# A change to a kernel

A Trainium2 kernel in raw Bass. Each change is traced through the code before it is run; then its result is given, and at the end why.

## The inputs

From the reference program:

~~~python
kernel_name = 'mk_decoder_postln_d1_seqx_r4_22a964'
~~~

The reference program's inputs, by name, type and shape:

~~~text
x: float32 [32, 256, 256]
ctx_1024: float32 [32, 120, 256]
L0_attn_latent_w: float32 [256, 72]
L0_attn_latent_b: float32 [72]
L0_attn_Wd_w: float32 [16, 256, 72]
L0_attn_Wd_b: float32 [16, 72]
L0_attn_out_w: float32 [1152, 256]
L0_attn_out_b: float32 [256]
L0_xattn_Wq: float32 [256, 16, 64]
L0_xattn_Wk: float32 [256, 16, 64]
L0_xattn_Wv: float32 [256, 16, 64]
L0_xattn_Wo: float32 [16, 64, 256]
L0_ffn_gate_w: float32 [16, 256]
L0_ffn_Wg: float32 [16, 512, 256]
L0_ffn_Wu: float32 [16, 512, 256]
L0_ffn_Wd: float32 [16, 256, 512]
L0_ffn_Ws_g: float32 [512, 256]
L0_ffn_Ws_u: float32 [512, 256]
L0_ffn_Ws_d: float32 [256, 512]
~~~

## The kernel

This version passes the check below. Parts that the changes do not touch are left out, as marked.

~~~python
from collections import namedtuple
from contextlib import ExitStack
import numpy as np
import concourse.bass as bass
from concourse import mybir
F32 = mybir.dt.float32
F32R = mybir.dt.float32r
U32 = mybir.dt.uint32
ALU = mybir.AluOpType
ACT = mybir.ActivationFunctionType
AXIS = mybir.AxisListType
P = 128
B, T, C = 32, 256, 256
H, L = 16, 72
S, DH = 120, 64
E, F = 16, 512
CAP = int(T * 2.0 / E)
KC = C // P
TT = T // P
NP = H // 2
SEQS = 4
BODY = SEQS * NP
BODIES = B // SEQS
# ... lines 24 to 27 left out
REST = 2 * L - P
AT = 96
GATHERS = B * CAP // P
N_W = 2 * KC * F + F // P * C
WD_PARTS = 4
# ... lines 33 to 47 left out
def upto(J, g, per=1, more=0):
    return J * (BODY * per) + (per * (g + 1) + more)
def upto_seq(J, b, per=1, more=0):
    return J * (SEQS * per) + (per * (b + 1) + more)
def upto_pair(J, pr, per=1, more=0):
    return J * (SEQS // 2 * per) + (per * (pr + 1) + more)
def upto_two(J, b, per=1, more=0):
# ... lines 55 to 61 left out
def two_exists(J, b):
    return not isinstance(J, int) or 0 <= 2 * J + b < B
# ... lines 64 to 71 stand in the diff
    pe.matmul(out, stat_hi, mov_hi, start=start, stop=False, skip_group_check=True)
    pe.matmul(out, stat_hi, mov_lo, start=False, stop=False, skip_group_check=True)
    return pe.matmul(out, stat_lo, mov_hi, start=False, stop=stop, skip_group_check=True)
def two(pe, out, stat_hi, stat_lo, mov_hi, mov_lo, start, stop):
    pe.matmul(out, stat_hi, mov_hi, start=start, stop=False, skip_group_check=True)
    rows = slice(0, AT + REST)
    return pe.matmul(out, stat_lo[rows], mov_lo[rows], start=False, stop=stop, skip_group_check=True)
Engines = namedtuple("Engines", "sync gpsimd tensor scalar vector")
class Alloc:
    def __init__(self, nc, ctx, tag, owner=None):
        self.nc, self.ctx, self.tag, self.sems = nc, ctx, tag, [] if owner is None else owner.sems
        if owner is None:
            ctx.callback(self.clear)
    def sb(self, name, shape, dt=F32):
        return self.ctx.enter_context(self.nc.sbuf_tensor(f"{self.tag}_{name}", shape, dt))
    def split(self, name, shape):
        return self.sb(name + "_hi", shape, F32R), self.sb(name + "_lo", shape, F32R)
    def sem(self, name):
        self.sems.append(self.nc.alloc_semaphore(name=f"{self.tag}_{name}"))
        return self.sems[-1]
    def clear(self):
        self.nc.clear_and_free_semaphores(self.sems)
        self.nc.all_engine_barrier()
# ... lines 95 to 100 stand in the diff
GROUP = 2 * NP
GROUPS = B // 2
def upto_slot(J, g, per=1, more=0):
    return J * (SA_BODY * per) + (per * (g + 1) + more)
def upto_group(J, c, per=1, more=0):
    return J * (SA_GROUPS * per) + (per * (c + 1) + more)
def upto_row(J, c, i, per=1, more=0):
    return J * (2 * SA_GROUPS * per) + (per * (2 * c + i + 1) + more)
def upto_tile(J, t, per=1, more=0):
# ... lines 110 to 112 left out
def group_exists(J, c):
    return not isinstance(J, int) or 0 <= SA_GROUPS * J + c < GROUPS
def pieces(j):
    out, row = [], j * P
    while row < (j + 1) * P:
        h, first = row // L, row % L
        end = min(L, first + (j + 1) * P - row)
        out.append((h, first, end, row - j * P))
        row += end - first
    return out
def moves(piece):
    _, first, end, _ = piece
    return 1 + (end > REST) + (first < REST)
TILE_MOVES = [sum(moves(piece) for piece in pieces(j)) for j in range(QT)]
def moved(J, t):
    later, t = divmod(t, SA_GROUPS * QT)
    own = [n for k, n in enumerate(TILE_MOVES * SA_GROUPS) if k % 2 == t % 2]
    return J * (16 * sum(own)) + 16 * (later * sum(own) + sum(own[:t // 2 + 1]))
CROSS = ("wv", "wk", "wq", "wo")
class CrossAhead:
    def __init__(self, al, first):
# ... lines 134 to 138 left out
        with ExitStack() as lent:
            self.w = {n: tuple(lent.enter_context(al.nc.sbuf_tensor(f"cross_{n}_{part}", self.shapes[n], F32R)) for part in ("hi", "lo"))
                      for n in CROSS}
            lent.enter_context(al.nc.sbuf_tensor("cross_between", [P, 2 * T], F32))
            self.raw = [lent.enter_context(al.nc.sbuf_tensor(f"cross_{n}_raw", [P, KC * H * DH], F32))[:] for n in CROSS[:-1]] + [wo_raw[:]]
        self.w_in = [al.sem(f"{n}_in") for n in CROSS]
        self.w_hi, self.w_lo = al.sem("w_hi"), al.sem("w_lo")
# ... lines 146 to 150 left out
def self_attention(nc, al, bank, ident, cross, d):
    x_hi, x_lo = al.split("xT", [P, 2, KC, 2, T])
    q_tile = al.sb("q_tile", [P, 2, 2, 2, T], F32R)
    q = al.sb("q", [P, RING, 2, 2, 2, T], F32R)
    kvT = al.sb("kvT", [P, 2, T])
    kvT_a, kvT_b = al.sb("kvT_a", [P, 2, 2, T], F32R), al.sb("kvT_b", [P, 2, 2, T], F32R)
    wd_hi, wd_lo = al.split("wd", [P, KC, H * L])
# ... lines 158 to 164 stand in the diff
    shift = al.sb("shift", [P, RING, 4])
    total = al.sb("total", [P, RING, 4])
    inverse = al.sb("inverse", [P, RING, 4])
# ... lines 168 to 175 stand in the diff
    y_hi, y_lo = al.split("y", [P, RING, 2, T])
# ... lines 177 to 179 left out
    al.sb("behind", [P, 2 * H * C - 4 * RING * T - 3 * 2 * TT * C])
    obias, half = al.sb("obias", [P, C]), al.sb("half", [P, TT])
# ... lines 182 to 189 stand in the diff
    wd_in = [al.sem(f"wd_in{n}") for n in range(WD_PARTS)]
    owhi_done, ow_done, obias_in = al.sem("owhi_done"), al.sem("ow_done"), al.sem("obias_in")
    ow_in = [al.sem(f"ow_in{n}") for n in range(2)]
# ... lines 193 to 199 stand in the diff
    ydup_done = al.sem("ydup_done")
    q_mm, qhi_done, qlo_done = al.sem("q_mm"), al.sem("qhi_done"), al.sem("qlo_done")
# ... lines 202 to 206 left out
        al.sem("st_done"), al.sem("mv_done"), al.sem("ve_done"), al.sem("rstd_done"), al.sem("x1_done"))
# ... lines 208 to 222 stand in the diff
    def ow_pair(p):
        cols, raw_cols = slice(2 * p * C, 2 * (p + 1) * C), slice(p % (NP // 2) * 2 * C, (p % (NP // 2) + 1) * 2 * C)
        return ow[:, :, cols], ow_raw[:, p // (NP // 2), :, raw_cols]
    def res_in_at(J, m):
        return RES_IN_FIRST if isinstance(J, int) and J == 0 and m < GROUP + RES_IN[0] else RES_IN
    def due(J, m, at):
        return [((m - at[i]) // GROUP, i) for i in range(2) if (m - at[i]) % GROUP == 0 and group_exists(J, (m - at[i]) // GROUP)]
    def sync(sp):
        def load_wd(n):
            sp.dma_start(wd_raw[:, :, wd_part(n)], d["wd"].rearrange("(k p) n -> p k n", p=P)[:, :, wd_part(n)]).then_inc(wd_in[n], 16)
# ... lines 233 to 235 left out
        def load_ow(n, a):
            part = slice(n * (H * C // 2), (n + 1) * (H * C // 2))
# ... lines 238 to 247 stand in the diff
        sp.dma_start(obias[:], d["obias"]).then_inc(obias_in, 16)
        sp.wait_ge(const, 8)
        def load_cross():
# ... lines 251 to 254 left out
            sp.wait_ge(q_mm, QT * GROUPS)
# ... lines 256 to 258 left out
        def slot(J, m):
            if isinstance(J, int) and J == SA_BODIES and m == 0:
# ... lines 261 to 273 stand in the diff
                        sp.dma_start(f32(q[L + at - REST:L + end - REST, r, hh, 0]),
                                     f32(q_tile[row + at - lo:row + n, t % 2, 0])).then_inc(landed, 16)
                    if lo < REST:
                        to = min(end, REST)
                        sp.dma_start(f32(q[AT + lo:AT + to, r, hh, 1]), f32(q_tile[row:row + to - lo, t % 2, 0])).then_inc(landed, 16)
            if u == X_NEXT and group_exists(J, c + 1):
# ... lines 280 to 294 left out
    def gpsimd(pool):
# ... lines 296 to 302 left out
        pool.affine_select(out=minus_low[:], in_=minus_low[:], compare_op=ALU.is_ge, fill=0.0, base=-L,
# ... lines 304 to 309 left out
        def split_x(J, c, i):
# ... lines 311 to 316 stand in the diff
                need_alone(pool, inv_done, upto_slot(J, g), spare_pool)
                for hh in range(2):
                    pool.tensor_scalar(prob[:, r, hh, 0:P], prob[:, r, hh, 0:P], inverse[:, r, 2 * hh:2 * hh + 1],
                                       1.0, ALU.mult, ALU.mult)
                    pool.tensor_scalar(prob[:, r, hh, P:3 * P], prob[:, r, hh, P:3 * P],
                                       inverse[:, r, 2 * hh + 1:2 * hh + 2], 1.0, ALU.mult, ALU.mult).then_inc(p_done, 1)
            g = m - PL
            if slot_exists(J, g):
# ... lines 325 to 327 left out
                pool.tensor_scalar(y_lo[AT:AT + REST, r], f32(y_hi[0:REST, r]), 1.0, 1.0, ALU.mult, ALU.mult).then_inc(ydup_done, 1)
# ... lines 329 to 339 left out
            for c, i in due(J, m, X1):
                need(pool, x1_out[i], upto_group(J, c - 1, 16))
                need_alone(pool, rstd_done, upto_row(J, c, i), spare_pool)
                for t in range(TT):
                    pool.tensor_scalar(x1[:, i, t], res[:, i, t], meanvar[:, i, t, 0:1], rstd[:, i, t:t + 1],
                                       ALU.subtract, ALU.mult).then_inc(x1_done, 1)
            for c, i in due(J, m, RES):
# ... lines 347 to 349 left out
                for t in range(TT):
                    pool.tensor_tensor(x_res[:, i, t], x_res[:, i, t], obias[:], ALU.add).then_inc(xres_done, 1)
                need(pool, xres_done, upto_row(J, c, i, TT))
            for c, i in due(J, m, RSTD):
                need(pool, ve_done, upto_row(J, c, i))
# ... lines 355 to 361 stand in the diff
            g = m - SL
            if slot_exists(J, g):
                c, p, i = g // GROUP, g % GROUP // 2, g % 2
                r, k = p % RING, c % 2
# ... lines 366 to 375 stand in the diff
                for hh in range(2):
                    need(pe, s_read, upto_slot(J, g - 1, 4, 2 * hh - 2))
                    for t in range(TT):
                        tk, keys = slice(t * P, t * P + P), slice(0, (t + 1) * P)
# ... lines 380 to 382 left out
            c, u = m // GROUP, m % GROUP
            if u == KV_MM and group_exists(J, c):
                need(pe, xlo_done, upto_row(J, c, 1))
                need(pe, qlo_done, upto_tile(J, c * QT - 1))
                for k in range(KC):
# ... lines 388 to 402 stand in the diff
                r, k, i = g % 2, g // GROUP % 2, g % 2
                if g % GROUP == 0:
                    need(pe, kv_done, upto_group(J, g // GROUP))
# ... lines 406 to 408 left out
                three(pe, out, kv_hi[:, k, i, 0], kv_lo[:, k, i, 0], pT_hi[:, r, :, 0:T], pT_lo[:, r, :, 0:T], True, False)
# ... lines 410 to 443 left out
    def scalar(act):
        def split_wd(n):
            act.wait_ge(wd_in[n], 16)
            act.activation(wd_hi[:, :, wd_part(n)], wd_raw[:, :, wd_part(n)], ACT.Copy).then_inc(w_hi, 1)
        def split_x(J, c, i):
            need(act, xT_in, upto_group(J, c, 32))
            need(act, q_mm, upto_tile(J, (c - 1) * QT - 1))
            act.activation(x_hi[:, c % 2, :, i], xT_raw[:, :, i], ACT.Copy).then_inc(xhi_done, 1)
        def split_cross(n, k):
            at = slice(k * H * DH, (k + 1) * H * DH)
            act.wait_ge(cross.w_in[n], 16)
            act.wait_ge(q_mm, QT * GROUPS)
            act.wait_ge(q_in[0], moved(0, GROUPS * QT - 2))
            act.wait_ge(q_in[1], moved(0, GROUPS * QT - 1))
# ... lines 458 to 469 stand in the diff
                need(act, kvT_mm, upto_group(J, c))
# ... lines 471 to 473 left out
                act.activation(kvT[:].rearrange("p i t -> p (i t)"), kv_bank(J, c)[:], ACT.Identity, bias=lbias[:, 0:1]).then_inc(kvT_done, 1)
# ... lines 475 to 485 stand in the diff
                r = g % RING
# ... lines 487 to 490 left out
                act.activation(y_hi[:, r].rearrange("l h t -> l (h t)"), PV[:], ACT.Copy).then_inc(yhi_done, 1)
            g = m - TL
            if slot_exists(J, g):
                r = g % 2
                for hh in range(2):
# ... lines 496 to 498 left out
                    act.activation(pT_hi[:, r, hh], TR[hh][:, 0:3 * P], ACT.Copy).then_inc(pThi_done, 1)
            if isinstance(J, int) and J == SA_BODIES and m in CROSS_SPLIT:
                split_cross(CROSS_SPLIT.index(m), 0)
            if u == KV_TR and group_exists(J, c):
                need(act, kv_tr, upto_group(J, c))
                need(act, pv_mm, upto_slot(J, (c - 1) * GROUP - 1))
                act.activation(kv_hi[:, c].rearrange("p i t l -> p (i t l)"), kv_bank(J, c)[:], ACT.Copy).then_inc(kvhi_done, 1)
            g = m - SL
            if slot_exists(J, g):
                r = g % RING
                for hh in range(2):
                    for t in range(TT):
                        n = 2 * hh + t
                        need(act, s_read, upto_slot(J, g, 4, n - 3))
                        cols = slice(0, P) if t == 0 else slice(P, 3 * P)
                        act.activation(prob[:, r, hh, cols], prob[:, r, hh, cols], ACT.Exp, bias=shift[:, r, n:n + 1],
# ... lines 515 to 522 stand in the diff
                act.activation(part, raw, ACT.Copy).then_inc(owhi_done, 1)
            if isinstance(J, int) and J == SA_BODIES and m in CROSS_SPLIT:
                split_cross(CROSS_SPLIT.index(m), 1)
        return slot
# ... lines 527 to 534 stand in the diff
            dve.wait_ge(cross.w_hi, KC * n + k + 1)
            dve.scalar_tensor_tensor(out=lo[:, at], in0=cross.raw[n][:, at], scalar=CROSS_SCALE if CROSS[n] == "wq" else 1.0,
                                     in1=f32(hi[:, at]), op0=ALU.mult, op1=ALU.subtract).then_inc(cross.w_lo, 1)
        def split_first_x(i):
            dve.wait_ge(xhi_done, i + 1)
            dve.tensor_tensor(x_lo[:, 0, :, i], xT_raw[:, :, i], f32(x_hi[:, 0, :, i]), ALU.subtract).then_inc(xlo_done, 1)
        split_first_x(0)
# ... lines 542 to 548 stand in the diff
            g = m - SL
# ... lines 550 to 556 stand in the diff
                    for t in range(TT):
                        n = 2 * hh + t
                        cols = slice(0, P) if t == 0 else slice(P, 3 * P)
                        dve.tensor_tensor_reduce(
                            out=prob[:, r, hh, cols], in0=SC[hh][:, t * T:t * T + (t + 1) * P],
                            in1=mask[:].rearrange("p a s -> p (a s)")[:, cols], scale=-SELF_SCALE, scalar=-MASKED,
                            op0=ALU.add, op1=ALU.min, accum_out=shift[:, r, n:n + 1]).then_inc(s_read, 1)
            g = m - IL
            if slot_exists(J, g):
                r = g % RING
# ... lines 567 to 576 stand in the diff
                need(dve, kvT_done, upto_group(J, c, 2))
                dve.scalar_tensor_tensor(out=kvT_a[:, c], in0=f32(kvT_a[:, c]), scalar=minus_low[:, 0:1], in1=kvT[:],
                                         op0=ALU.mult, op1=ALU.add).then_inc(kvTa_done, 1)
            g = m - PL
            if slot_exists(J, g):
                r = g % RING
                need(dve, yhi_done, upto_slot(J, g))
                dve.tensor_tensor(y_lo[0:AT, r].rearrange("l h t -> l (h t)"), PV[0:AT, :],
                                  f32(y_hi[0:AT, r].rearrange("l h t -> l (h t)")), ALU.subtract).then_inc(ylo_done, 1)
# ... lines 586 to 594 left out
            if u == KV_TR and group_exists(J, c):
                need(dve, kvhi_done, upto_group(J, c))
                dve.tensor_tensor(kv_lo[:, c].rearrange("p i t l -> p (i t l)"), kv_bank(J, c)[:],
                                  f32(kv_hi[:, c].rearrange("p i t l -> p (i t l)")), ALU.subtract).then_inc(kv_done, 1)
            last = isinstance(J, int) and J == SA_BODIES
            for c, i in due(J, m, (READ[0], READ[0]) if last else READ):
                need(dve, o_mm, upto_slot(J, c * GROUP + LAST + i))
                need(dve, xres_done, upto_row(J, c, i, TT))
                dve.tensor_tensor(res[:, i].rearrange("p t c -> p (t c)"), O[i][:, 0:TT * C],
                                  x_res[:, i].rearrange("p t c -> p (t c)"), ALU.add).then_inc(o_read, 1)
            for c, i in due(J, m, STATS):
# ... lines 606 to 608 left out
                need_alone(dve, st_done, upto_row(J, c, i, TT), spare_dve)
                for t in range(TT):
# ... lines 611 to 618 stand in the diff
                dve.scalar_tensor_tensor(out=part, in0=f32(part), scalar=minus_low[:, 0:1], in1=raw,
                                         op0=ALU.mult, op1=ALU.add).then_inc(ow_done, 1)
            if isinstance(J, int) and J == SA_BODIES and m in CROSS_SPLIT:
                split_cross(CROSS_SPLIT.index(m), 1)
        return slot
    done = {"const": Later(const, 8), "xT_in": Later(xT_in, 32 * GROUPS), "res_in": [Later(res_in[i], 16 * GROUPS) for i in range(2)],
            "kvT_mm": Later(kvT_mm, GROUPS), "kv_tr": Later(kv_tr, GROUPS), "q_mm": Later(q_mm, QT * GROUPS), "s_mm": Later(s_mm, 2 * B * NP),
# ... lines 626 to 631 left out
def cross_attention(nc, al, bank, ident, weight_of, token_of, first, cross, d):
# ... lines 633 to 664 left out
    XT, M, QK, SC, TR, CX, O = *bank[0:3], bank[3:5], *bank[5:8]
# ... lines 666 to 680 left out
    q_mm, qhi_done, qlo_done = al.sem("q_mm"), al.sem("qhi_done"), al.sem("qlo_done")
# ... lines 682 to 693 left out
    QL, SL, IL, TL, CL, OL = 2, 4, 5, 6, 8, 10
# ... lines 695 to 701 left out
    WEIGHTS = WG, WU, WD
    first.pool_lo, first.pool_lo_at = first_done, SEQS
# ... lines 704 to 708 left out
    def sync(sp):
        def slot(J, m):
            if isinstance(J, int) and J == BODIES and m == 0:
                sp.wait_ge(v_mm, 2 * B)
                sp.wait_ge(k_mm, B // 2 * NP)
                load_expert(sp, first.raw[:], first.loaded, d, 0)
            if isinstance(J, int) and J == BODIES and m == W1_IN:
                sp.wait_ge(q_mm, B * NP)
                load_expert(sp, first.next_raw[:], first.next_loaded, d, 1)
            if m % NP == 0:
                i = m // NP
                pr = i // 2
                if isinstance(J, int) and J == 0 and i == 0:
                    sp.wait_ge(cross.o_mm, B * NP)
                    sp.dma_start(gate_raw[:], d["gate"].rearrange("(k p) e -> p k e", p=P)).then_inc(gate_in, 16)
                if isinstance(J, int) and J == 0 and i == 2:
                    for k in range(2):
                        sp.wait_ge(cross.x1_out[k], 16 * GROUPS)
                if i % 2 == 0 and seq_exists(J, i) and not (isinstance(J, int) and J == 0 and i == 0):
                    need(sp, clo_done, upto_pair(J, pr - 1))
                    for k in range(2):
                        sp.dma_start(cT_raw[:, :, k], d["ctxT"][J * SEQS + (i + k)].rearrange("(k p) s -> p k s", p=P)).then_inc(c_in, 16)
                if seq_exists(J, i) and not (isinstance(J, int) and J == 0 and i < 2):
                    need(sp, x_tr, upto_seq(J, i - 2))
                    sp.dma_start(x_raw[:, i % 2], d["x1"][J * SEQS + i].rearrange("(t p) c -> p t c", p=P)).then_inc(x_in[i % 2], 16)
                if seq_exists(J, i - 2):
                    need(sp, o_read, upto_seq(J, i - 3))
                    sp.dma_start(x_res[:], d["x1"][J * SEQS + (i - 2)].rearrange("(t p) c -> p t c", p=P)).then_inc(res_in, 16)
                if seq_exists(J, i - 3):
                    k = (i - 3) % 2
                    need(sp, x2_done, upto_seq(J, i - 3))
                    for to in ("x2", "acc"):
                        sp.dma_start(d[to][J * SEQS + (i - 3)].rearrange("(t p) c -> p t c", p=P), x2[:, k]).then_inc(x2_out[k], 16)
                    need_alone(sp, x2Tlo_done, upto_seq(J, i - 3), spare_sp)
                    sp.dma_start(d["x2T"][J * SEQS + (i - 3)], f32(x2T[:].rearrange("p h k t -> p (h k t)"))).then_inc(x2T_out, 16)
        return slot
    def gpsimd(pool):
# ... lines 746 to 762 left out
        def slot(J, m):
# ... lines 764 to 788 left out
            if isinstance(J, int) and J == BODIES and m == W1_LO:
                for n in range(4):
                    at = slice(n * 512, n * 512 + 512)
# ... lines 792 to 795 left out
    def tensor(pe):
        first_use = {1: (cross.w_lo, KC), QL: (cross.w_lo, KC * (len(CROSS) - 1)), SL: (const, 5), QL + 1: (cross.o_read, B), CL: (const, 7),
                     OL: (cross.w_lo, KC * (len(CROSS) - 1) + 1), GATE: (gate_done, 1)}
        def slot(J, m):
# ... lines 800 to 854 left out
            if step_exists(J, g):
# ... lines 856 to 859 left out
                Q, K = qk_bank(J, g)[:, 0:T], qk_bank(J, g)[:, T:T + 2 * S]
# ... lines 861 to 931 left out
    def scalar(act):
        def slot(J, m):
# ... lines 934 to 1014 left out
            if isinstance(J, int) and J == BODIES and m in W0_HI:
                at = WEIGHTS[W0_HI.index(m)]
# ... lines 1017 to 1019 left out
            if isinstance(J, int) and J == BODIES and m in W1_HI:
                at = WEIGHTS[W1_HI.index(m)]
# ... lines 1022 to 1026 left out
    def vector(dve):
        def slot(J, m):
# ... lines 1029 to 1041 left out
            if m % NP in (1, 2) and seq_exists(J, m // NP):
# ... lines 1043 to 1046 left out
                for hh in range(2):
                    at = (slice(None), b % 2, slice(n * NP // 2, (n + 1) * NP // 2), slice(hh * 2 * DH, hh * 2 * DH + DH))
# ... lines 1049 to 1069 left out
            if step_exists(J, g):
# ... lines 1071 to 1075 left out
                if b == 0:
                    for hh in range(2):
                        at = (slice(hh * DH, hh * DH + DH), slice(None), p, slice(hh * S, hh * S + S))
# ... lines 1079 to 1184 left out
CHUNK = 512
CHUNKS = B * CAP // CHUNK
XBODY = 2 * CHUNKS
XBODIES = E // 2
# ... lines 1189 to 1198 left out
def whole(eng, sa_slot, ca_slot, ex_part, sa_first, sa_end, ca_first, ca_after, ex_first, ex_after):
    def ex_body(J):
        for m in range(XBODY):
            for part in PARTS_OF_CHUNK:
                ex_part(J, m, part)
    def sa_body(J):
        for m in range(SA_BODY):
            sa_slot(J, m)
    def ca_body(J):
        for m in range(BODY):
            ca_slot(J, m)
    over_bodies(eng, sa_body, sa_first, sa_end, SA_BODIES)
    for m in range(SA_BODY):
        sa_slot(SA_BODIES, m)
        if m >= CROSS_FROM:
            ca_slot(0, m - CROSS_FROM)
    for m in range(SA_BODY - CROSS_FROM, BODY):
        ca_slot(0, m)
    over_bodies(eng, ca_body, ca_first, BODIES, BODIES, begin=1)
    for u in range(2 * BODY):
        if u < (ca_after - BODIES) * BODY:
            ca_slot(BODIES + u // BODY, u % BODY)
        for m, part in EXPERTS_AT.get(u, ()):
            ex_part(0, m, part)
    for m in range(XBODY):
        for part in PARTS_OF_CHUNK:
            if (m, part) not in EXPERTS_AHEAD:
                ex_part(0, m, part)
    over_bodies(eng, ex_body, ex_first, XBODIES, ex_after, begin=1)
class FirstExpert:
    def __init__(self, al):
        with ExitStack() as lent:
            self.raw = lent.enter_context(al.nc.sbuf_tensor("first_w_raw", [P, N_W], F32))
            self.hi, self.lo = (lent.enter_context(al.nc.sbuf_tensor(f"first_w_{n}", [P, N_W], F32R)) for n in ("hi", "lo"))
            self.x_raw = lent.enter_context(al.nc.sbuf_tensor("first_x_raw", [P, 2, TILES, C], F32))
            self.next_raw = lent.enter_context(al.nc.sbuf_tensor("next_w_raw", [P, N_W], F32))
            lent.enter_context(al.nc.sbuf_tensor("first_between", [P, 2 * N_W], F32))
            self.next_hi, self.next_lo = (lent.enter_context(al.nc.sbuf_tensor(f"next_w_{n}", [P, N_W], F32R)) for n in ("hi", "lo"))
# ... lines 1237 to 1242 left out
class ExpertWeights:
    def __init__(self, al, first):
        al.sb("first", [P, 4 * N_W + 2 * TILES * C])
        self.w_raw, self.w_in = [first.raw, first.next_raw], [first.loaded, first.next_loaded]
        self.w_hi, self.w_lo = [first.hi, first.next_hi], [first.lo, first.next_lo]
# ... lines 1248 to 1250 left out
        hi = [al.sb(n + "_hi", shape, F32R) for n, shape in shared]
        al.sb("next", [P, 2 * N_W])
        lo = [al.sb(n + "_lo", shape, F32R) for n, shape in shared]
# ... lines 1254 to 1259 left out
def experts(al, bank, ident, weight_of, token_of, ahead, first, done, d):
    w_raw, w_hi, w_lo, w_in, whi_done, wlo_done = (
# ... lines 1262 to 1264 left out
    x_hi, x_lo = al.split("x", [P, 2, KC, CHUNK])
# ... lines 1266 to 1277 left out
    DB, GB, UB = bank[2:4], bank[4:6], bank[6:8]
# ... lines 1279 to 1298 left out
    def starts(J, b, n=0):
        return isinstance(J, int) and 2 * J + b == n
    def n_of(J, n, per=1, more=0):
# ... lines 1302 to 1319 left out
    PARTS = slice(0, 2 * KC * F), slice(2 * KC * F, N_W)
# ... lines 1321 to 1330 left out
    def sync(sp):
        def part(J, n, f):
            if f == 0:
                e = n // CHUNKS
                if exists(J, n) and n % CHUNKS == 0 and not (isinstance(J, int) and J == 0):
                    if isinstance(J, int) and J == 1:
                        sp.wait_ge(first.lo_done, 3 + e)
                        sp.wait_ge(first.pool_lo, first.pool_lo_at + 4 * e)
                    else:
                        need(sp, wlo_done, split_by(J, e - 2, 1))
                    if isinstance(J, int) and J == 1:
                        for k, (at, name, inner) in enumerate(((WG, "eg", F), (WU, "eu", F), (WD, "ed", C))):
                            sp.wait_ge(hid_done, FT * e + k + 1)
                            sp.dma_start(w_raw[e][:, at].rearrange("p (k n) -> p k n", n=inner),
                                         d[name][J * 2 + e].rearrange("(k p) n -> p k n", p=P)).then_inc(w_in[e], 16)
                    else:
                        load_expert(sp, w_raw[e][:], w_in[e], d, J * 2 + e)
                if isinstance(J, int) and J == 1 and n == 2:
                    sp.wait_ge(first.o_mm, B * NP)
                    for k, ((raw, _, _), name) in enumerate(zip(ahead.shared, ("sg", "su", "sd"))):
                        sp.wait_ge(hid_done, 2 * FT + k + 1)
                        sp.dma_start(raw[:], d[name].rearrange("(k p) n -> p k n", p=P)).then_inc(ahead.shared_in, 16)
        def shared_body(J):
            for i in range(2):
                if two_exists(J, i):
                    need(sp, su_mm, upto_two(J, i - 2, FP))
                    sp.dma_start(f32(sx[:, i].rearrange("p h k t -> p (h k t)")), d["x2T"][J * 2 + i]).then_inc(sx_in[i].own, 16)
                if two_exists(J, i - 2):
                    if starts(J, i - 2):
                        for k in range(2):
                            sp.wait_ge(added[k], 16 * TILES * ALL // 2)
                    need(sp, o_read, upto_two(J, i - 3))
                    sp.dma_start(x_res[:], d["acc"][J * 2 + (i - 2)].rearrange("(t p) c -> p t c", p=P)).then_inc(res_in.own, 16)
                if two_exists(J, i - 4):
                    k = i % 2
                    need(sp, y_done, upto_two(J, i - 4))
                    sp.dma_start(d["out"][J * 2 + (i - 4)].rearrange("(t p) c -> p t c", p=P), y[:, k]).then_inc(y_out[k], 16)
        def shared():
            for i in range(2):
                sp.wait_ge(first.x2_out[i], 32 * (B // 2))
            sp.wait_ge(first.x2T_out, 16 * B)
            over_bodies(sp, shared_body, 2, B // 2, B // 2 + 2)
            for i in range(2):
                sp.wait_ge(y_out[i], 16 * (B // 2))
        return part, shared
# ... lines 1376 to 1427 left out
    def tensor(pe):
        def split_done(J, n, part):
            e, _ = of_chunk(J, n)
# ... lines 1431 to 1475 left out
        def down_half(n, second):
            if exists(0, n):
# ... lines 1478 to 1485 left out
                for f in range(FT // 2, FT) if second else range(FT // 2):
                    need(pe, hlo_done, n_of(0, n, FT, f - FT + 1))
                    for t in range(CHUNK // P):
                        ts = slice(t * P, t * P + P)
                        to = DB[t // 2][:, (t % 2) * C:(t % 2) * C + C]
# ... lines 1491 to 1494 left out
        def down(J, n):
            if exists(J, n):
# ... lines 1497 to 1502 left out
                for t in range(CHUNK // P):
                    ts = slice(t * P, t * P + P)
                    to = DB[t // 2][:, (t % 2) * C:(t % 2) * C + C]
# ... lines 1506 to 1509 left out
        def shared_body(J):
            for m in range(2):
# ... lines 1512 to 1529 left out
                if two_exists(J, b):
# ... lines 1531 to 1537 left out
                    for t in range(TT):
                        ts = slice(t * P, t * P + P)
                        to = DB[i][:, t * C:t * C + C]
# ... lines 1541 to 1546 left out
    def scalar(act):
        def split(J, e, part):
            at = PARTS[part]
# ... lines 1550 to 1624 left out
    def vector(dve):
        def split(J, e, part):
            at = PARTS[part]
# ... lines 1628 to 1722 left out
def program(nc, d):
    with ExitStack() as ctx:
        al = Alloc(nc, ctx, "all")
        bank = [ctx.enter_context(nc.psum_tensor(f"bank{i}", [P, 512], F32)) for i in range(8)]
# ... lines 1727 to 1730 left out
        with nc.Block() as block:
            @block.gpsimd
            def _(pool):
# ... lines 1734 to 1739 left out
        first = FirstExpert(whole_program)
        with ExitStack() as lent:
            cross = CrossAhead(Alloc(nc, lent, "early", whole_program), first)
            with ExitStack() as sa_lent:
                sa, done = self_attention(nc, Alloc(nc, sa_lent, "sa", whole_program), bank, ident, cross, d)
            ca = cross_attention(nc, Alloc(nc, lent, "ca", whole_program), bank, ident, weight_of, token_of, first, cross, d)
        ahead = ExpertWeights(Alloc(nc, ctx, "ahead", whole_program), first)
        ex = experts(Alloc(nc, ctx, "ex", whole_program), bank, ident, weight_of, token_of, ahead, first, done, d)
        with nc.Block() as block:
# ... lines 1749 to 1775 stand in the diff
    from concourse.bass_utils import run_bass_kernel_spmd
    def a(name):
        return np.asarray(inputs[name])
    def t(name):
        return np.swapaxes(a(name), -1, -2)
    def again(v, axis):
        return np.concatenate((v, np.take(v, range(REST, L), axis)), axis)
    ow = a("L0_attn_out_w").reshape(H, L, C).transpose(1, 0, 2).reshape(L, H * C)
    laid = {
# ... lines 1785 to 1790 stand in the diff
        "obias": np.broadcast_to(a("L0_attn_out_b"), (P, C)),
        "wq": a("L0_xattn_Wq").reshape(C, H * DH), "wk": a("L0_xattn_Wk").reshape(C, H * DH),
        "wv": a("L0_xattn_Wv").reshape(C, H * DH),
        "wo": a("L0_xattn_Wo").reshape(NP, P, C).transpose(1, 0, 2).reshape(P, NP * C),
# ... lines 1795 to 1809 left out
~~~

## The check

Each version is built for the chip and then run in the instruction-level simulator with its race detector on. The run must end, and the outputs must be finite and agree with the reference within bounds. A version can fail by a data race, a semaphore race, a deadlock, NaN or inf, wrong values, a read of memory that it has not written, or a refusal by the build. The simulator fills memory that was never written with NaN and refuses most reads of bytes that still belong to an earlier tile. The race detector takes semaphore waits and drains, with what follows from them, as order. Queue order serves between TensorE's matmuls and transposes, except in the row-tile case below; on another engine it does not order a compute instruction's write after an earlier compute instruction's read, whatever the distance. It also counts as data races, when nothing orders them, two engines on one PSUM bank and 32-partition quadrant, reads included; two matmuls from different row tiles of one tiling mode into one bank and quadrant; and two Pool instructions in which different Q7 cores both read or both write the same 16 partitions, the cores being counted from each operand's start partition. A wait on an engine's compute instruction covers its earlier compute instructions. Most reads of SBUF or PSUM bytes last written under another tensor's name are refused, padding included.

## Change 1, to the kernel above

~~~diff
--- before.py
+++ after.py
@@ -64,8 +64,9 @@
 def over_bodies(eng, body, first, end, after, begin=0):
     for J in range(begin, first):
         body(J)
-    with eng.bass.Fori(first, end, engines=(eng.engine,), hint_back_edge=True) as J:
-        body(J)
+    if first < end:
+        with eng.bass.Fori(first, end, engines=(eng.engine,), hint_back_edge=True) as J:
+            body(J)
     for J in range(end, after):
         body(J)
 def three(pe, out, stat_hi, stat_lo, mov_hi, mov_lo, start, stop):
@@ -95,6 +96,7 @@
 def f32(ap):
     return ap.bitcast(F32)
 QT = H * L // P
+DIRECT = 4
 SA_BODY = 32
 SA_BODIES = B * NP // SA_BODY
 SA_GROUPS = SA_BODY // (2 * NP)
@@ -158,7 +160,7 @@
     lw_hi, lw_lo = al.split("lw", [P, KC, P])
     xT_raw = al.sb("xT_raw", [P, KC, 2, T])
     ow = al.sb("ow", [P, 2, H * C], F32R)
-    qbias, lbias = al.sb("qbias", [P, QT]), al.sb("lbias", [P, 1])
+    qbias, lbias, hbias = al.sb("qbias", [P, QT]), al.sb("lbias", [P, 1]), al.sb("hbias", [P, DIRECT])
     minus_low = al.sb("minus_low", [P, 1])
     mask = al.sb("mask", [P, 3, P])
     kv_hi, kv_lo = al.split("kv", [P, 2, 2, TT, P])
@@ -168,8 +170,10 @@
     with ExitStack() as first:
         wd_raw = first.enter_context(nc.sbuf_tensor("sa_wd_raw", [P, KC, H * L], F32))
         lw_raw = first.enter_context(nc.sbuf_tensor("sa_lw_raw", [P, KC, P], F32))
-        used = KC * (H * L + P)
+        used = KC * (H * L + P) + 3 * KC * DIRECT * P
         first.enter_context(nc.sbuf_tensor("sa_between", [P, (RING + 4) * 2 * 3 * P - used], F32))
+        wh_raw = first.enter_context(nc.sbuf_tensor("sa_wh_raw", [P, KC, DIRECT * P], F32))
+        wh_hi, wh_lo = (first.enter_context(nc.sbuf_tensor(f"sa_wh_{n}", [P, KC, DIRECT * P], F32R)) for n in ("hi", "lo"))
         ow_raw = first.enter_context(nc.sbuf_tensor("sa_ow_raw", [P, 2, 2, H * C // 2], F32))
     prob = al.sb("prob", [P, RING, 2, 3 * P])
     pT_hi, pT_lo = al.split("pT", [P, 2, 2, 3 * P])
@@ -182,8 +186,11 @@
     stats, meanvar = al.sb("stats", [P, 2, TT, 6]), al.sb("meanvar", [P, 2, TT, 2])
     var_eps, rstd = al.sb("var_eps", [P, 2, TT]), al.sb("rstd", [P, 2, TT])
     Q, SC, TR, PV, O = bank[0], bank[1:3], bank[3:5], bank[5], bank[6:8]
-    def q_bank(J, t):
-        return O[1] if isinstance(J, int) and J == 0 and t == 1 else Q
+    HEAD = Q, O[1], *TR
+    def direct(J, t):
+        return isinstance(J, int) and J == 0 and t is not None and t < DIRECT // 2
+    def heads(t):
+        return [(h, h // 2, h % 2) for h in (2 * t, 2 * t + 1)]
     def kv_bank(J, c):
         return PV if isinstance(J, int) and SA_GROUPS * J + c == 0 else Q
     lw_in, bias_in, w_hi, w_lo, const = al.sem("lw_in"), al.sem("bias_in"), al.sem("w_hi"), al.sem("w_lo"), al.sem("const")
@@ -193,7 +200,9 @@
     xT_in = al.sem("xT_in")
     res_in = [al.sem(f"res_in{i}") for i in range(2)]
     x1_out, o_mm, o_read = cross.x1_out, cross.o_mm, cross.o_read
-    q_in, q_first = [al.sem(f"q_in{i}") for i in range(2)], al.sem("q_first")
+    q_in = [al.sem(f"q_in{i}") for i in range(2)]
+    wh_in, head_mm, head_hi, head_lo, head_dup = (
+        [al.sem(f"wh_in{n}") for n in range(DIRECT // 2)], al.sem("head_mm"), al.sem("head_hi"), al.sem("head_lo"), al.sem("head_dup"))
     xhi_done, xlo_done, xres_done = al.sem("xhi_done"), al.sem("xlo_done"), al.sem("xres_done")
     kvT_mm, kvT_done, kvTa_done, kvTb_done = al.sem("kvT_mm"), al.sem("kvT_done"), al.sem("kvTa_done"), al.sem("kvTb_done")
     kv_tr, kvhi_done, kv_done = al.sem("kv_tr"), al.sem("kvhi_done"), al.sem("kv_done")
@@ -208,15 +217,17 @@
     spare_dve, spare_pool, spare_sp = cross.spare["dve"], cross.spare["pool"], cross.spare["sp"]
     def wd_part(n):
         return slice(n * H * L // WD_PARTS, (n + 1) * H * L // WD_PARTS)
+    def wh_part(n):
+        return slice(n * 2 * P, (n + 1) * 2 * P)
     KV_MM, KV_TR = 0, 1
-    Q_SLOT, Q_SLOT_FIRST = (2, 3, 5, 6, 8, 9, 11, 12, 14), (1, 2, 5, 6, 8, 9, 11, 12, 14)
+    Q_SLOT, Q_SLOT_FIRST = (2, 3, 5, 6, 8, 9, 11, 12, 14), (1, 2, 3, 5, 8, 10, 11, 13, 14)
     X_NEXT, X_SPLIT = 3, (8, 11)
     SL, IL, TL, PL, OL = 6, 7, 8, 10, 12
     LAST = GROUP - 2
     RES_IN, RES_IN_FIRST, RES = (13, 14), (19, 20), (GROUP + 6, GROUP + 9)
     READ, STATS, RSTD, X1 = (LAST + OL + 1, LAST + OL + 2), (GROUP + 14, 2 * GROUP + 2), (GROUP + 15, 2 * GROUP + 3), (2 * GROUP + 2, 2 * GROUP + 5)
     CROSS_SPLIT = (6, 7, 8)
-    OW_LOAD, OW_SPLIT, WO_LOAD = (6, 8), (4, 5, 7, 9, 13, 14, 15, 17), 2 * GROUP - 4
+    OW_LOAD, OW_SPLIT, WO_LOAD = (6, 8), (5, 7, 8, 9, 13, 14, 15, 17), 2 * GROUP - 4
     def tile_at(J, m):
         slots = Q_SLOT_FIRST if isinstance(J, int) and J == 0 and m < GROUP else Q_SLOT
         return m // GROUP * QT + slots.index(m % GROUP) if m % GROUP in slots else None
@@ -238,10 +249,14 @@
             sp.dma_start(ow_raw[:, n, a], d[("ow_a", "ow_b")[a]][:, part]).then_inc(ow_in[n], 16)
         load_xT(0, 0)
         sp.dma_start(lw_raw[:], d["lw"].rearrange("(k p) n -> p k n", p=P)).then_inc(lw_in, 16)
-        load_wd(0)
-        sp.dma_start(qbias[:], d["qbias"]).then_inc(bias_in, 16)
-        sp.dma_start(lbias[:], d["lbias"]).then_inc(bias_in, 16)
-        for n in range(1, WD_PARTS):
+        for n in range(DIRECT // 2):
+            sp.dma_start(wh_raw[:, :, wh_part(n)], d["wh"].rearrange("(k p) n -> p k n", p=P)[:, :, wh_part(n)]).then_inc(wh_in[n], 16)
+            if n == 0:
+                for to, name in ((qbias, "qbias"), (lbias, "lbias"), (hbias, "hbias")):
+                    sp.dma_start(to[:], d[name]).then_inc(bias_in, 16)
+        sp.sem_inc(q_in[0], 16 * (TILE_MOVES[0] + moves(pieces(2)[0])))
+        sp.sem_inc(q_in[1], 16 * TILE_MOVES[1])
+        for n in range(WD_PARTS):
             load_wd(n)
         for a in range(2):
             load_ow(0, a)
@@ -261,13 +276,15 @@
                 load_cross()
             c, u = m // GROUP, m % GROUP
             t = tile_at(J, m)
-            if t is not None and group_exists(J, c):
+            if t is not None and group_exists(J, c) and not direct(J, t):
                 j = t % QT
                 need_alone(sp, qlo_done, upto_tile(J, t), spare_sp)
                 need(sp, s_mm, upto_slot(J, c * GROUP + 2 * (pieces(j)[-1][0] // 2 - RING) + 1, 2))
                 for h, lo, end, row in pieces(j):
+                    if isinstance(J, int) and J == 0 and t < QT and h < DIRECT:
+                        continue
                     n, r, hh = end - lo, h // 2 % RING, h % 2
-                    landed = q_first if isinstance(J, int) and J == 0 and t == 1 and row == 0 else q_in[t % 2]
+                    landed = q_in[t % 2]
                     sp.dma_start(f32(q[lo:end, r, hh]), f32(q_tile[row:row + n, t % 2])).then_inc(landed, 16)
                     if end > REST:
                         at = max(lo, REST)
@@ -311,6 +328,11 @@
             need(pool, xhi_done, upto_row(J, c, i))
             pool.tensor_tensor(x_lo[:, c % 2, :, i], xT_raw[:, :, i], f32(x_hi[:, c % 2, :, i]), ALU.subtract).then_inc(xlo_done, 1)
         def slot(J, m):
+            if direct(J, tile_at(J, m)):
+                for h, r, hh in heads(tile_at(J, m)):
+                    pool.wait_ge(head_hi, h + 1)
+                    pool.tensor_scalar(q[AT:AT + REST, r, hh, 1], f32(q[0:REST, r, hh, 0]), 1.0, 1.0, ALU.mult, ALU.mult).then_inc(head_dup, 1)
+                    pool.wait_ge(head_dup, h + 1)
             g = m - IL
             if slot_exists(J, g):
                 r = g % RING
@@ -355,7 +377,8 @@
                 pool.tensor_tensor(rstd[:, i], var_eps[:, i], half[:], ALU.pow).then_inc(rstd_done, 1)
         return slot
     def tensor(pe):
-        first_use = {KV_MM: (w_lo, 1)} | {Q_SLOT_FIRST[2 * n]: (w_lo, n + 2) for n in range(WD_PARTS)}
+        first_use = {KV_MM: (w_lo, 1)} | {Q_SLOT_FIRST[n]: (w_lo, n + 2) for n in range(DIRECT // 2)}
+        first_use |= {Q_SLOT_FIRST[2 * n]: (w_lo, n + 2 + DIRECT // 2) for n in range(DIRECT // 4, WD_PARTS)}
         def slot(J, m):
             if isinstance(J, int) and J == 0 and m in first_use:
                 pe.wait_ge(*first_use[m])
@@ -366,10 +389,9 @@
                 if g % GROUP == 0:
                     need(pe, kvTa_done, upto_group(J, c))
                     need(pe, kvTb_done, upto_group(J, c, 2))
-                if isinstance(J, int) and J == 0 and g == 0:
-                    pe.wait_ge(q_in[0], moved(0, 0))
-                    pe.wait_ge(q_first, 16 * moves(pieces(1)[0]))
-                    pe.sem_inc(q_in[1], 16 * moves(pieces(1)[0]))
+                if isinstance(J, int) and J == 0 and c == 0 and i == 0 and p < DIRECT // 2:
+                    pe.wait_ge(head_lo, 2 * p + 2)
+                    pe.wait_ge(head_dup, 2 * p + 2)
                 elif i == 0:
                     for t in (c * QT + p, c * QT + p + 1):
                         need(pe, q_in[t % 2], moved(J, t))
@@ -388,15 +410,24 @@
                     mm = three(pe, kv_bank(J, c)[:], lw_hi[:, k], lw_lo[:, k], x_hi[:, c, k], x_lo[:, c, k], k == 0, k == KC - 1)
                 mm.then_inc(kvT_mm, 1)
             t = tile_at(J, m)
-            if t is not None and group_exists(J, c):
+            if direct(J, t):
+                for h, _, _ in heads(t):
+                    w = slice(h * P, h * P + P)
+                    for k in range(KC):
+                        mm = three(pe, HEAD[h][:], wh_hi[:, k, w], wh_lo[:, k, w], x_hi[:, c, k], x_lo[:, c, k], k == 0, k == KC - 1)
+                    mm.then_inc(head_mm, 1)
+                pe.sem_inc(q_mm, 1)
+            elif t is not None and group_exists(J, c):
                 j = t % QT
                 w = slice(j * P, j * P + P)
                 if j == 0 and kv_bank(J, c) is Q:
                     need(pe, kv_done, upto_group(J, c))
-                elif q_bank(J, t) is Q:
+                elif isinstance(J, int) and J == 0 and t == DIRECT // 2:
+                    pe.wait_ge(head_lo, 1)
+                else:
                     need(pe, qlo_done, upto_tile(J, t - 1))
                 for k in range(KC):
-                    mm = three(pe, q_bank(J, t)[:], wd_hi[:, k, w], wd_lo[:, k, w], x_hi[:, c, k], x_lo[:, c, k], k == 0, k == KC - 1)
+                    mm = three(pe, Q[:], wd_hi[:, k, w], wd_lo[:, k, w], x_hi[:, c, k], x_lo[:, c, k], k == 0, k == KC - 1)
                 mm.then_inc(q_mm, 1)
             g = m - PL
             if slot_exists(J, g):
@@ -458,12 +489,15 @@
             act.wait_ge(s_mm, 2 * B * NP)
             act.activation(cross.flat(n)[0][:, at], cross.raw[n][:, at], ACT.Copy,
                            scale=CROSS_SCALE if CROSS[n] == "wq" else 1.0).then_inc(cross.w_hi, 1)
+        def split_wh(n):
+            act.wait_ge(wh_in[n], 16)
+            act.activation(wh_hi[:, :, wh_part(n)], wh_raw[:, :, wh_part(n)], ACT.Copy).then_inc(w_hi, 1)
         split_x(0, 0, 0)
         act.wait_ge(lw_in, 16)
         act.activation(lw_hi[:], lw_raw[:], ACT.Copy).then_inc(w_hi, 1)
         split_x(0, 0, 1)
-        split_wd(0)
-        act.wait_ge(bias_in, 32)
+        split_wh(0)
+        act.wait_ge(bias_in, 48)
         def slot(J, m):
             c, u = m // GROUP, m % GROUP
             if u == KV_MM and group_exists(J, c):
@@ -475,11 +509,17 @@
                 need(act, s_mm, upto_slot(J, (c - 1) * GROUP - 1, 2))
                 act.activation(kvT_a[:, c].rearrange("p i t -> p (i t)"), kv_bank(J, c)[:], ACT.Identity, bias=lbias[:, 0:1]).then_inc(kvT_done, 1)
             t = tile_at(J, m)
-            if t is not None and group_exists(J, c):
+            if direct(J, t):
+                for h, r, hh in heads(t):
+                    act.wait_ge(head_mm, h + 1)
+                    act.activation(q[:, r, hh, 0].rearrange("p i t -> p (i t)"), HEAD[h][:], ACT.Identity,
+                                   bias=hbias[:, h:h + 1]).then_inc(head_hi, 1)
+                act.sem_inc(qhi_done, 1)
+            elif t is not None and group_exists(J, c):
                 j = t % QT
                 need(act, q_mm, upto_tile(J, t))
                 need(act, q_in[t % 2], moved(J, t - 2))
-                act.activation(q_tile[:, t % 2, 0].rearrange("p i t -> p (i t)"), q_bank(J, t)[:], ACT.Identity,
+                act.activation(q_tile[:, t % 2, 0].rearrange("p i t -> p (i t)"), Q[:], ACT.Identity,
                                bias=qbias[:, j:j + 1]).then_inc(qhi_done, 1)
             g = m - PL
             if slot_exists(J, g):
@@ -515,8 +555,10 @@
                                        scale=-1.0, accum_out=total[:, r, n:n + 1]).then_inc(exp_done, 1)
             if u in X_SPLIT and group_exists(J, c + 1):
                 split_x(J, c + 1, X_SPLIT.index(u))
-            if isinstance(J, int) and J == 0 and 0 < m < WD_PARTS:
-                split_wd(m)
+            if isinstance(J, int) and J == 0 and m < DIRECT // 2 - 1:
+                split_wh(m + 1)
+            if isinstance(J, int) and J == 0 and 0 < m <= WD_PARTS:
+                split_wd(m - 1)
             if isinstance(J, int) and J == 0 and m in OW_SPLIT:
                 part, raw = ow_pair(OW_SPLIT.index(m))
                 act.wait_ge(ow_in[OW_SPLIT.index(m) // (NP // 2)], 32)
@@ -527,8 +569,12 @@
     def vector(dve):
         def split_wd(n):
             at = (slice(None), slice(None), wd_part(n))
+            dve.wait_ge(w_hi, n + 2 + DIRECT // 2)
+            dve.tensor_tensor(wd_lo[at], wd_raw[at], f32(wd_hi[at]), ALU.subtract).then_inc(w_lo, 1)
+        def split_wh(n):
+            at = (slice(None), slice(None), wh_part(n))
             dve.wait_ge(w_hi, n + 2)
-            dve.tensor_tensor(wd_lo[at], wd_raw[at], f32(wd_hi[at]), ALU.subtract).then_inc(w_lo, 1)
+            dve.tensor_tensor(wh_lo[at], wh_raw[at], f32(wh_hi[at]), ALU.subtract).then_inc(w_lo, 1)
         def split_cross(n, k):
             at = slice(k * H * DH, (k + 1) * H * DH)
             hi, lo = cross.flat(n)
@@ -542,7 +588,7 @@
         dve.wait_ge(w_hi, 1)
         dve.tensor_tensor(lw_lo[:], lw_raw[:], f32(lw_hi[:]), ALU.subtract).then_inc(w_lo, 1)
         split_first_x(1)
-        split_wd(0)
+        split_wh(0)
         dve.wait_ge(const, 8)
         def slot(J, m):
             c, u = m // GROUP, m % GROUP
@@ -550,7 +596,7 @@
             if slot_exists(J, g):
                 r = g % RING
                 if isinstance(J, int) and J == 0 and g == 0:
-                    dve.wait_ge(w_lo, 1 + WD_PARTS)
+                    dve.wait_ge(w_lo, 1 + DIRECT // 2 + WD_PARTS)
                 need(dve, p_tr, upto_slot(J, g - RING, 2))
                 for hh in range(2):
                     need_alone(dve, s_mm, upto_slot(J, g, 2, hh - 1), spare_dve)
@@ -567,10 +613,17 @@
                 need(dve, exp_done, upto_slot(J, g, 4))
                 dve.reciprocal(inverse[:, r], total[:, r]).then_inc(inv_done, 1)
             t = tile_at(J, m)
-            if t is not None and group_exists(J, c):
+            if direct(J, t):
+                for h, r, hh in heads(t):
+                    dve.wait_ge(head_hi, h + 1)
+                    dve.scalar_tensor_tensor(out=q[0:L, r, hh, 1].rearrange("p i t -> p (i t)"), in0=HEAD[h][0:L], scalar=hbias[0:L, h:h + 1],
+                                             in1=f32(q[0:L, r, hh, 0].rearrange("p i t -> p (i t)")),
+                                             op0=ALU.add, op1=ALU.subtract).then_inc(head_lo, 1)
+                dve.sem_inc(qlo_done, 1)
+            elif t is not None and group_exists(J, c):
                 j = t % QT
                 need(dve, qhi_done, upto_tile(J, t))
-                dve.scalar_tensor_tensor(out=q_tile[:, t % 2, 1].rearrange("p i t -> p (i t)"), in0=q_bank(J, t)[:], scalar=qbias[:, j:j + 1],
+                dve.scalar_tensor_tensor(out=q_tile[:, t % 2, 1].rearrange("p i t -> p (i t)"), in0=Q[:], scalar=qbias[:, j:j + 1],
                                          in1=f32(q_tile[:, t % 2, 0].rearrange("p i t -> p (i t)")),
                                          op0=ALU.add, op1=ALU.subtract).then_inc(qlo_done, 1)
             if u == KV_MM and group_exists(J, c):
@@ -611,8 +664,10 @@
                     dve.bn_aggr(meanvar[:, i, t], stats[:, i, t]).then_inc(mv_done, 1)
                 need(dve, mv_done, upto_row(J, c, i, TT))
                 dve.tensor_scalar(var_eps[:, i], meanvar[:, i, :, 1], EPS, None, ALU.add).then_inc(ve_done, 1)
-            if isinstance(J, int) and J == 0 and 0 < m < WD_PARTS:
-                split_wd(m)
+            if isinstance(J, int) and J == 0 and m < DIRECT // 2 - 1:
+                split_wh(m + 1)
+            if isinstance(J, int) and J == 0 and 0 < m <= WD_PARTS:
+                split_wd(m - 1)
             if isinstance(J, int) and J == 0 and m in OW_SPLIT:
                 part, raw = ow_pair(OW_SPLIT.index(m))
                 dve.wait_ge(owhi_done, OW_SPLIT.index(m) + 1)
@@ -1749,27 +1804,27 @@
             @block.sync
             def _(sp):
                 chunk_part, shared = ex.sync(sp)
-                whole(sp, sa.sync(sp), ca.sync(sp), chunk_part, 2, SA_BODIES - 1, 1, BODIES + 1, 2, XBODIES)
+                whole(sp, sa.sync(sp), ca.sync(sp), chunk_part, SA_BODIES, SA_BODIES, 1, BODIES + 1, 2, XBODIES)
                 shared()
             @block.gpsimd
             def _(pool):
                 chunk_part, shared = ex.gpsimd(pool)
-                whole(pool, sa.gpsimd(pool), ca.gpsimd(pool), chunk_part, 2, SA_BODIES - 1, 1, BODIES + 1, 2, XBODIES + 1)
+                whole(pool, sa.gpsimd(pool), ca.gpsimd(pool), chunk_part, SA_BODIES, SA_BODIES, 1, BODIES + 1, 2, XBODIES + 1)
                 shared()
             @block.tensor
             def _(pe):
                 chunk_part, shared = ex.tensor(pe)
-                whole(pe, sa.tensor(pe), ca.tensor(pe), chunk_part, 1, SA_BODIES, 2, BODIES + 2, 2, XBODIES + 1)
+                whole(pe, sa.tensor(pe), ca.tensor(pe), chunk_part, SA_BODIES, SA_BODIES, 2, BODIES + 2, 2, XBODIES + 1)
                 shared()
             @block.scalar
             def _(act):
                 chunk_part, shared = ex.scalar(act)
-                whole(act, sa.scalar(act), ca.scalar(act), chunk_part, 2, SA_BODIES - 1, 2, BODIES + 2, 2, XBODIES + 1)
+                whole(act, sa.scalar(act), ca.scalar(act), chunk_part, SA_BODIES, SA_BODIES, 2, BODIES + 2, 2, XBODIES + 1)
                 shared()
             @block.vector
             def _(dve):
                 chunk_part, shared = ex.vector(dve)
-                whole(dve, sa.vector(dve), ca.vector(dve), chunk_part, 2, SA_BODIES - 1, 2, BODIES + 2, 2, XBODIES + 1)
+                whole(dve, sa.vector(dve), ca.vector(dve), chunk_part, SA_BODIES, SA_BODIES, 2, BODIES + 2, 2, XBODIES + 1)
                 shared()
 def kernel(**inputs):
     import concourse.bacc as bacc
@@ -1785,6 +1840,8 @@
         "x": a("x"), "xT": t("x"), "ctxT": t("ctx_1024"),
         "wd": a("L0_attn_Wd_w").transpose(1, 0, 2).reshape(C, H * L),
         "lw": again(a("L0_attn_latent_w"), 1),
+        "wh": again(a("L0_attn_Wd_w")[:DIRECT], 2).transpose(1, 0, 2).reshape(C, DIRECT * P),
+        "hbias": again(a("L0_attn_Wd_b")[:DIRECT], 1).T,
         "ow_a": again(ow, 0),
         "ow_b": np.concatenate((ow, np.zeros((AT - L, H * C), ow.dtype), ow[:REST], np.zeros((P - AT - REST, H * C), ow.dtype))),
         "qbias": a("L0_attn_Wd_b").reshape(QT, P).T, "lbias": again(a("L0_attn_latent_b").reshape(L, 1), 0),
~~~

### Trace

**Step 1. Inventory, in diff order.**
- `over_bodies`: emits `Fori` only if `first < end`.
- `DIRECT = 4`; new `hbias` [P,4].
- Scratch: `used` grows; new `wh_raw`, `wh_hi`, `wh_lo` stand after `sa_between` and before `ow_raw`.
- `q_bank` and `q_first` go; `HEAD = Q, O[1], TR[0], TR[1]`, `direct`, `heads` and semaphores `wh_in[2]`, `head_mm/hi/lo/dup` come in.
- `Q_SLOT_FIRST` and `OW_SPLIT` change.
- sync: loads `wh` in two parts and three biases, two `sem_inc` on `q_in`, skips heads 0..3 in body 0's first group.
- Pool: copies 16 rows of q per head. PE: per-head matmuls, new waits. ACT and DVE: write q directly; `split_wh`; `split_wd` one slot later.
- `whole`: all self-attention bodies unrolled. Host: `wh`, `hbias`.

**Step 2. Scratch layout.** `RING`'s line is left out. prob is RING·768 floats and pT_hi plus pT_lo is 3072, so the region is (RING+4)·768. `used` = 2·1280 + 3072 = 5632. With RING = 4 the region is 6144 and `sa_between` is 512. RING = 4 also makes `behind` 8192−4096−3072 = 1024, consistent. Offsets: wd_raw 0..2304, lw_raw to 2560, between to 3072, wh_raw 3072..4096, wh_hi to 5120, wh_lo to 6144. `ow_raw` stays at 6144, over y. So wh lies exactly over pT.

Can pT be written while wh is live? pT_hi is first written at slot 8, after PE transposes that follow the head matmuls in PE order. Those matmuls waited on `w_lo`, so DVE's reads of wh_raw are covered as well. prob over wd_raw: DVE waits `w_lo >= 1+2+4 = 7` at g = 0, and its wd splits are at slots 1..4. This is ordered.

**Step 3. Weight counters.** ACT `w_hi`: lw 1, wh0 2, wh1 3 (slot 0), wd0..wd3 4..7 (slots 1..4). DVE waits n+2 for wh and n+4 for wd, which match. PE `first_use` = {0:1, 1:2, 2:3, 3:5, 8:6, 11:7}. Each wd part is 288 columns. Tile 2 (256..383) needs parts 0,1, hence 5; tile 4 (512..639) needs part 2, hence 6; tile 6 (768..895) needs part 3, hence 7. All match. DVE's wd1 comes at slot 2 and needs only head matmuls of slots 1 and 2, which need `w_lo` 3 from slot 0, so no cycle arises.

**Step 4. Move counts.** Tile 0: h0 3, h1[0:56] 3, total 6. Tile 1: h1[56:72] 2, h2 3, h3[0:40] 3, total 8. Tile 2: h3[40:72] 2, h4 3, h5[0:24] 3, total 8. `q_in[0]` gets 16·(6+2) = 128 and `q_in[1]` gets 128. In body 0, tile 2 skips only h3 and moves 6·16 = 96, giving 224 = `moved(0,2)`. Could the head start of 32 let a wait pass early? ACT's tile 2 waits 96, which stood for tile 0 only and needs no DMA. Tile 4 waits the full 224. The last totals, used by `split_cross`, are unchanged.

**Step 5. Sequencer increments.** `pe.sem_inc(q_mm, 1)`, `act.sem_inc(qhi_done, 1)` and `dve.sem_inc(qlo_done, 1)` may fire before the engine work ends. Does anyone rely on values 1 or 2? Tile 2 is the first printed consumer: ACT waits `q_mm` 3, DVE waits `qhi_done` 3, sync waits `qlo_done` 3. Each third increment sits on a real instruction, and it covers the earlier ones. PE avoids `qlo_done` for tile 2 by `pe.wait_ge(head_lo, 1)`; tile 3 waits for 3. `split_x` for c = 1 asks for zero. No early consumer is printed.

**Step 6. PSUM banks.** Head 0 is in Q. PE rewrites Q at slot 3 after `head_lo` 1, which follows `head_hi` 1, so both readers have finished. Heads 2 and 3 are in TR, first reused at slot 8 or later. The transposes consume probabilities that DVE began at slot 6, after its slot 2 head reads, and `head_lo` 4 is waited at g = 2 too. O[1] returns at slot 13. DVE reads each bank only after ACT's `head_hi`, so no two readers share a bank.

**Step 7. Contents of q.** Old layout: part 0 has hi rows 0..71, then rows 16..71 at 72..127; part 1 has lo at 0..71 and hi rows 0..15 at 96..111. `again` over 72 outputs gives 128 columns in the same order, and `hbias` follows it. ACT writes all of part 0, DVE writes rows 0..71 of part 1, Pool writes 96..111. PE waits `head_lo` and `head_dup` ≥ 2p+2, which is 2 at g = 0 and 4 at g = 2; `head_hi` is implied.

Rows 72..95 of part 1 were never moved by the old DMAs either, yet `two` reads rows 0..111, so an initial fill exists. Its line is left out. Could it collide with the new writers? DVE waits `const` 8 first; ACT and Pool do not visibly do so. Part 0 needs no fill, nor do rows 96..111, so a fill of only rows up to 95 in part 1 touches neither. A wider fill could race, and that cannot be decided here.

**Step 8. Pool copy.** Input starts at partition 0, output at 96, 16 rows, all in SBUF. The Trainium skill's GPSIMD page says consecutive Pool instructions are no barrier between cores; each copy is followed by `pool.wait_ge(head_dup, h + 1)`.

**Step 9. ow split against y.** y's slot r lies over pair p = r of `ow_raw`'s first half. Splits are now at 5,7,8,9; y_hi is written at 10,11,12,13. PV(g) consumes pT_lo(g), made by DVE at slot 8+g: 8,9,10,11, each later than the matching split. This orders DVE's raw reads before ACT's y writes.

**Step 10. q reuse and first-group slots.** Pairs p = 2..7 run at slots 10,12,…,20. Tiles 2..8 are at 3,5,8,10,11,13,14. p = 3 needs tile 4 (slot 8), p = 4 needs tile 5 (slot 10), p = 5 needs tile 6 (slot 11). Sync for tile 4 waits S of g = 1 (slot 7); tile 7 waits g = 7 (slot 13). There is no cycle.

**Step 11. Biases, unrolling, space.** `bias_in` is 3·16 = 48, the full count of all three. DVE's hbias read follows `head_hi`. With first = end = 8, `range(0, 8)` runs every body once, then the tail with J = 8; special cases test J == 0 or J == SA_BODIES. `hbias` shifts later tensors by a few bytes. Cross raw covers floats 16896..23040, which ends exactly with xT_raw, ahead of hbias. `wo_raw` and the cross-attention layout are left out, as is the semaphore total, which grows by five.

**Step 12. Weighing.** No printed line yields a fault. The riskiest new access is PE reading directly written q at g = 0, closed by `pe.wait_ge(head_lo, 2 * p + 2)` and `pe.wait_ge(head_dup, 2 * p + 2)`. What remains open is the extent of the initial q fill, then the shifted overlays. The forecast is a pass, with a data race as the main alternative.

Verdict before the run: it passes the check (chance of passing: 76 in 100).

### Result

The version passed the check. It also gave the right result on a Trainium2 chip.

## Why change 1 passed

A near version failed with a data race:

~~~text
RaceCondition: Serialization hazard (Pool instruction with Q7 core 0 writing SBUF partitions 96-111 then Pool instruction with Q7 core 6 writing SBUF partitions 96-111): the earlier instruction is Pool instruction #22 and engine Pool is only synchronized with Pool instructions through #20 when the current instruction issues; two Q7 cores both reading, or both writing, the same 16 SBUF partitions at the same time can corrupt data and hang the Pool engine (seen on trn2 hardware). Make the Pool engine wait for the earlier instruction's completion before it issues the current one.
Earlier instruction:
[cut]
~~~

From that version to this one:

~~~diff
--- before.py
+++ after.py
@@ -333,4 +333,5 @@
                     pool.wait_ge(head_hi, h + 1)
                     pool.tensor_scalar(q[AT:AT + REST, r, hh, 1], f32(q[0:REST, r, hh, 0]), 1.0, 1.0, ALU.mult, ALU.mult).then_inc(head_dup, 1)
+                    pool.wait_ge(head_dup, h + 1)
             g = m - IL
             if slot_exists(J, g):
~~~

The easiest place to break is the new Pool copy. Its input is `q[0:REST, r, hh, 0]`, its output `q[AT:AT + REST, r, hh, 1]`: 16 rows, written to partitions 96 to 111. By the check's rule and the message, Q7 cores are counted from the operand's start partition, so core 0 writes those rows. A Pool instruction whose output starts at partition 0 and spans 128 partitions writes the same rows with core 6. Different tensors do not help, since the hazard is on the partitions.

`pool.wait_ge(head_dup, h + 1)`, after each copy, makes Pool wait for that copy's completion before its next instruction. Only this line was added to the near version. There Pool was synchronized only through #20 when the core 6 writer issued, and #22, a core 0 writer of partitions 96-111, was still open. The earlier instruction is likely one of these copies, since the added wait stands after them alone and removed the fault. The later one is not named; it is likely the full-width `prob` scaling of slot 7, the first full-width Pool write printed after the copies of slots 1 and 2.

The GPSIMD page supports the first half: completion does not hold back the next Pool instruction, and cores run on independently. PE's own `pe.wait_ge(head_dup, 2 * p + 2)` reaches Pool only through later waits: `inv_done` for g = 0 follows PE's wait for `head_dup` 2, so it covers the copies of heads 0 and 1 but not those of heads 2 and 3. That fits a Pool synchronized through #20 with #22 still open.

The trace in hindsight. The forecast was right. Step 8 decided it: it noted input at partition 0, output at 96, and quoted the wait that the near version lacked. It stopped short of saying that core 0 writes rows which core 6 writes in a full-width instruction, and step 12 named PE's read of q as the riskiest access instead. Steps 2 (RING), 6 and 9 (transpose and PV lines), 7 (extent of the q fill) and 11 (cross layout, semaphore total) rested on left-out lines. The pass settles, for the simulator, that the fill does not race and that the shifted overlays and semaphore count are accepted; the chip run gave the right result.

To carry over. When a change adds a Pool instruction whose output starts at a nonzero partition, count its Q7 cores from that start and check for a completion wait before the next Pool instruction that writes the same 16 partitions with another core.
